# A change to a kernel

A Trainium2 kernel in raw Bass. Each change is traced through the code before it is run; then its result is given, and at the end why.

## The inputs

The reference program's inputs, by name, type and shape:

~~~text
x: float32 [4096, 128]
adj: float32 [4096, 4096]
L0_gnn_W1: float32 [128, 128]
L0_gnn_f1: float32 [4096]
L0_gnn_W2: float32 [128, 128]
L0_gnn_f2: float32 [4096]
L1_gnn_W1: float32 [128, 128]
L1_gnn_W2: float32 [128, 128]
L1_gnn_Wf: float32 [128, 128]
~~~

## The kernel

This version passes the check below. Lines that stand in the diff are not repeated here, as marked.

~~~python
import numpy as np
import concourse.bass as bass
import concourse.mybir as mybir
F32 = mybir.dt.float32
F32R = mybir.dt.float32r
ALU = mybir.AluOpType
ACT = mybir.ActivationFunctionType
P = 128
N = 4096
D = 128
IB = 512
NI = N // IB
RC = IB // P
TC = 2
TW = TC * IB
NT = N // (TC * P)
KEPT = 2
NS = NT - KEPT
LEAD = 3
RING = 7
# ... lines 21 to 28 stand in the diff
    place = [(base + 31) // 32 * 32]
    def sb(name, free, dtype, at=None):
        if at is None:
            at = place[0]
            place[0] += -(-free * 4 // 32) * 32
        return nc.alloc_sbuf_tensor_at(name, [P, free], dtype, offset=at), at
    v = [[None, None], [None, None]]
    v[0][0], _ = sb("v_even_high", N, F32R)
    v[0][1], _ = sb("v_even_low", N, F32R)
    v[1][0], odd_at = sb("v_odd_high", N, F32R)
    v[1][1], odd_low_at = sb("v_odd_low", N, F32R)
    x_t, _ = sb("x_t", N, F32, odd_at)
    tanh_tiles, _ = sb("tanh_tiles", TANHS * TW, F32, odd_at)
    late_tiles, _ = sb("late_tiles", KEPT * TW, F32, odd_low_at)
    kept, kept_at = sb("kept", NI * KEPT * TW, F32)
    kept_r, _ = sb("kept_r", NI * KEPT * TW, F32R, kept_at)
    KB = KEPT * TW
    H4_HIGH, H4_LOW, H3, RESIDUAL = 0, IB, 2 * IB, 3 * IB
    ring, _ = sb("ring", RING * TW, F32)
    high, _ = sb("high", SPLITS * TW, F32R)
    low, _ = sb("low", SPLITS * TW, F32R)
    h3_high, _ = sb("h3_high", 2 * IB, F32R)
    h3_low, _ = sb("h3_low", 2 * IB, F32R)
    out_t, _ = sb("out_t", IB, F32)
    rows, _ = sb("rows", IB, F32)
    x1_t, _ = sb("x1_t", IB, F32)
    w, _ = sb("w", 5 * D, F32)
    filt, _ = sb("filt", 2 * NI * RC, F32)
    ident, _ = sb("ident", P, F32)
    stats, _ = sb("stats", RC * 6, F32)
    moments, _ = sb("moments", RC * 2, F32)
    variance, _ = sb("variance", RC, F32)
    rstd, _ = sb("rstd", RC, F32)
    power, _ = sb("power", RC, F32)
    minus, _ = sb("minus", RC, F32)
    shift, _ = sb("shift", RC, F32)
    assert place[0] <= nc.sbuf_usable_end, (place[0], nc.sbuf_usable_end)
    acc = nc.alloc_psum_tensor("acc", [P, 2 * IB], F32)
    score = nc.alloc_psum_tensor("score", [P, 2 * TW], F32)
    small = nc.alloc_psum_tensor("small", [P, IB], F32)
    small2 = nc.alloc_psum_tensor("small2", [P, IB], F32)
    sem = {}
    for name in (
        "weights_loaded", "late_loaded", "x_loaded", "stored",
        "tile_used", "rows_ready", "x1t_ready", "h34_ready", "score_ready",
        "high_ready", "out_t_ready", "v_high_ready", "x1t_copied", "h3_copied", "h4_high_ready",
        "h3_high_ready", "tanh_ready", "norm_ready",
        "low_ready", "rows_taken", "v_low_ready", "stats_ready", "stats_seen", "moments_ready", "variance_ready",
        "h4_low_ready", "signed_ready", "last_norm_ready",
        "power_ready", "pool_low_ready", "rstd_ready", "partial_ready", "residual_ready", "h3_low_ready", "shift_ready", "minus_ready",
    ):
# ... lines 80 to 89 stand in the diff
        return late_tiles[:, (t - NS) * TW:(t - NS + 1) * TW]
    def split_slot(buffer, t):
        return buffer[:, (t % SPLITS) * TW:(t % SPLITS + 1) * TW]
    def tanh_slot(t):
# ... lines 94 to 99 stand in the diff
        return buffer[:, bass.ds(block * KB + part, IB)]
    def chunk(c):
        return slice(c * D, (c + 1) * D)
# ... lines 103 to 142 stand in the diff
                              x_rows[bass.ds(I * P, P), :]).then_inc(sem["x_loaded"], 16)
        def store_rows(J):
            sp.wait_ge(sem["norm_ready"], NI + J + 1)
            nc.sync.dma_start(out[bass.ds(J * P, P), :], rows[:, :]).then_inc(sem["stored"], 16)
        sp.sem_inc(sem["stored"], 16)
        nc.sync.dma_start(w[:, :], weights[:, :]).then_inc(sem["weights_loaded"], 16)
        nc.sync.dma_start(filt[:, :], filters[:, :]).then_inc(sem["weights_loaded"], 16)
        nc.sync.dma_start(ident[:, :], identity[:, :]).then_inc(sem["weights_loaded"], 16)
# ... lines 151 to 235 stand in the diff
            if q < LAST:
                pe.wait_ge(sem["rows_taken"], J + NI * (q + 1))
            if q == 3:
                if not (isinstance(J, int) and J == 0):
                    pe.wait_ge(sem["v_low_ready"], J + NI * LAST)
            if q == LAST:
                pe.wait_ge(sem["rows_taken"], J + NI * (q + 1))
                pe.wait_ge(sem["v_low_ready"], NI * (LAST + 1))
            for c in range(RC):
                if q == 1:
                    last = nc.tensor.matmul(small[:, chunk(c)], lhsT=out_t[:, c * P:(c + 1) * P],
                                            rhs=weight(W2), start=True, stop=True)
                else:
                    last = nc.tensor.transpose(small[:, chunk(c)], out_t[:, c * P:(c + 1) * P], ident[:, :])
            last.then_inc(sem["rows_ready"], 1)
        def transposed_x1(J):
            pe.wait_ge(sem["norm_ready"], J + 1)
            for c in range(RC):
                last = nc.tensor.transpose(small2[:, c * P:(c + 1) * P], rows[:, chunk(c)], ident[:, :])
            last.then_inc(sem["x1t_ready"], 1)
        def scores_operands(J):
            pe.wait_ge(sem["x1t_copied"], J + 1)
            nc.tensor.matmul(small[:, :], lhsT=weight(W3), rhs=x1_t[:, :], start=True, stop=True)
            nc.tensor.matmul(small2[:, :], lhsT=weight(W4), rhs=x1_t[:, :],
                             start=True, stop=True).then_inc(sem["h34_ready"], 1)
        def value_rows(J):
            pe.wait_ge(sem["h3_copied"], J + 1)
            for c in range(RC):
                last = nc.tensor.matmul(small[:, chunk(c)], lhsT=x1_t[:, c * P:(c + 1) * P],
                                        rhs=weight(WF), start=True, stop=True)
            last.then_inc(sem["rows_ready"], 1)
        def epilogue(q, J, t, at):
            if t == at["transpose"]:
                transposed_rows(q, J)
            if q == 3 and t == at["transpose2"]:
                transposed_x1(J)
            if q == 3 and t == at["project"]:
                scores_operands(J)
            if q == 3 and t == at["project2"]:
                value_rows(J)
        def scores(I, t):
            if not (isinstance(I, int) and I == 0 and t < 2):
                pe.wait_ge(sem["tanh_ready"], I * NT + (t - 1))
            for c in range(TC):
                J = t * TC + c
                g, r = J // RC, J % RC
                at = g * KB + r * P
                h4_high = kept_r[:, at + H4_HIGH:at + H4_HIGH + P]
                h4_low = kept_r[:, at + H4_LOW:at + H4_LOW + P]
                z = score[:, (t % 2) * TW + c * IB:(t % 2) * TW + (c + 1) * IB]
                b_high, b_low = (buf[:, bass.ds((I % 2) * IB, IB)] for buf in (h3_high, h3_low))
                nc.tensor.matmul(z, lhsT=h4_high, rhs=b_high, start=True, stop=False)
                nc.tensor.matmul(z, lhsT=h4_high, rhs=b_low, start=False, stop=False)
                last = nc.tensor.matmul(z, lhsT=h4_low, rhs=b_high, start=False, stop=True)
# ... lines 290 to 312 stand in the diff
        for t in range(NT - LEAD):
            if (t + LEAD) % TC == 0:
                pe.wait_ge(sem["h4_low_ready"], (t + LEAD) // TC + 1)
            scores(0, t + LEAD)
            if t % TC == 0:
                pe.wait_ge(sem["v_low_ready"], LAST * NI + t // TC + 1)
            product(LAST, 0, t)
            epilogue(3, NI - 1, t, CLOSE)
        with pe.Fori(0, NI - 1) as J:
            pe.wait_ge(sem["h3_low_ready"], J + 2)
            pe.wait_ge(sem["v_low_ready"], (LAST + 1) * NI)
            for t in range(LEAD):
                scores(J + 1, t)
                product(LAST, J, NT - LEAD + t)
            for t in range(NT - LEAD):
                scores(J + 1, t + LEAD)
                product(LAST, J + 1, t)
                epilogue(LAST, J, t, CLOSE)
        for t in range(NT - LEAD, NT):
            product(LAST, NI - 1, t)
# ... lines 333 to 366 stand in the diff
                src = small[:, :]
            else:
                act.wait_ge(sem["rows_taken"], J + (NI + q * NI + 1))
                src = rows[:, :]
            nc.scalar.copy(group(v[(q + 1) % 2][0], J), src).then_inc(sem["v_high_ready"], 1)
        def norm(q, J):
            n = J + (NI if q == LAST else 0)
            act.wait_ge(sem["shift_ready"], n + 1)
            for c in range(RC):
                last = nc.scalar.activation(rows[:, chunk(c)], rows[:, chunk(c)], ACT.Identity,
                                            bias=shift[:, c:c + 1], scale=rstd[:, c:c + 1])
            last.then_inc(sem["norm_ready"], 1)
        def copy_x1t(J):
            act.wait_ge(sem["x1t_ready"], J + 1)
            nc.scalar.copy(x1_t[:, :], small2[:, :]).then_inc(sem["x1t_copied"], 1)
        def copy_h34(J):
            act.wait_ge(sem["h34_ready"], J + 1)
            nc.scalar.copy(kept_part(kept, J, H3), small[:, :]).then_inc(sem["h3_copied"], 1)
            nc.scalar.copy(kept_part(kept_r, J, H4_HIGH), small2[:, :]).then_inc(sem["h4_high_ready"], 1)
        def hf_high(J):
            act.wait_ge(sem["rows_ready"], (J + 1) * 2 + LAST * NI)
            nc.scalar.copy(group(v[0][0], J), small[:, :]).then_inc(sem["v_high_ready"], 1)
# ... lines 389 to 397 stand in the diff
                norm(q, J)
            if q == 3 and t == at["x1t"]:
                copy_x1t(J)
            if q == 3 and t == at["project_out"]:
# ... lines 402 to 425 stand in the diff
            split_high(LAST, 0, t)
            epilogue(3, NI - 1, t, CLOSE)
            if t == H3_SPLIT:
                act.wait_ge(sem["h3_copied"], 2)
                h3_split(1, 1)
        with act.Fori(0, NI - 1) as J:
            tanh_of(J + 1, 0)
            split_high(LAST, J, NT - 1)
            for t in range(NT - 1):
                tanh_of(J + 1, t + 1)
                split_high(LAST, J + 1, t)
                epilogue(LAST, J, t, CLOSE)
                if t == H3_SPLIT:
                    h3_split((J + 2) % NI, J % 2)
        split_high(LAST, NI - 1, NT - 1)
# ... lines 441 to 456 stand in the diff
            nc.vector.tensor_tensor(tanh_slot(t), tanh_slot(t), tile_in_last(t),
                                    ALU.mult).then_inc(sem["signed_ready"], 1)
        def scale_rows(q, J):
            dve.wait_ge(sem["rows_ready"], J + (NI + q * NI + 1))
            if not (q == 0 and isinstance(J, int) and J == 0):
                dve.wait_ge(sem["v_high_ready"], J + NI * (q + 1))
            f = filt[:, bass.ds(J * RC + (q // 2) * NI * RC, RC)]
            nc.vector.tensor_tensor(rows[:, :].rearrange("p (c d) -> p c d", c=RC),
                                    small[:, :].rearrange("p (c d) -> p c d", c=RC),
                                    f.rearrange("p (c o) -> p c o", o=1).to_broadcast([P, RC, D]),
                                    ALU.mult).then_inc(sem["rows_taken"], 1)
        def operand_low(q, J):
            dve.wait_ge(sem["v_high_ready"], J + (NI * (q + 1) + 1))
            if q in (0, 2):
                dve.wait_ge(sem["rows_taken"], J + (NI + q * NI + 1))
            src = small if q in (1, 3) else rows
            last = nc.vector.tensor_tensor(group(v[(q + 1) % 2][1], J), src[:, :],
                                           group(v[(q + 1) % 2][0], J), ALU.subtract)
            last.then_inc(sem["v_low_ready"], 1)
            if q == 1:
                dve.wait_ge(sem["v_low_ready"], J + (NI * (q + 1) + 1))
                dve.sem_inc(sem["rows_taken"], 1)
        def add_residual(q, J):
            if q == LAST:
                dve.wait_ge(sem["rows_ready"], J + (NI + q * NI + NI + 1))
                dve.wait_ge(sem["residual_ready"], NI + 1)
                dve.wait_ge(sem["stored"], (J + 1) * 16)
            else:
                dve.wait_ge(sem["rows_ready"], J * 2 + (NI + q * NI + 1))
                dve.wait_ge(sem["x_loaded"], (J + 1) * 16)
                dve.wait_ge(sem["residual_ready"], J + 1)
            nc.vector.tensor_tensor(rows[:, :], small[:, :], kept_part(kept, J, RESIDUAL),
                                    ALU.add).then_inc(sem["rows_taken"], 1)
        def row_stats(q, J):
            dve.wait_ge(sem["rows_taken"], J + (NI + q * NI + 1))
            for c in range(RC):
                last = nc.vector.bn_stats(stats[:, c * 6:(c + 1) * 6], rows[:, chunk(c)])
            last.then_inc(sem["stats_ready"], 1)
        def row_moments(q, J):
            n = J + (NI if q == LAST else 0)
            dve.wait_ge(sem["stats_ready"], n + 1)
            dve.sem_inc(sem["stats_seen"], 1)
            for c in range(RC):
                last = nc.vector.bn_aggr(moments[:, c * 2:(c + 1) * 2], stats[:, c * 6:(c + 1) * 6])
            last.then_inc(sem["moments_ready"], 1)
            dve.wait_ge(sem["moments_ready"], n + 1)
            nc.vector.tensor_scalar(variance[:, :].rearrange("p (c o) -> p c o", o=1),
                                    moments[:, :].rearrange("p (c o) -> p c o", o=2)[:, :, 1:2],
                                    EPS, None, ALU.add).then_inc(sem["variance_ready"], 1)
        def norm_last():
            dve.wait_ge(sem["rstd_ready"], 2 * NI)
            for c in range(RC):
                last = nc.vector.tensor_scalar(rows[:, chunk(c)], rows[:, chunk(c)],
                                               moments[:, c * 2:c * 2 + 1], rstd[:, c:c + 1],
                                               ALU.subtract, ALU.mult)
            last.then_inc(sem["last_norm_ready"], 1)
        def h4_low(J):
            dve.wait_ge(sem["h4_high_ready"], J + 1)
            nc.vector.tensor_tensor(kept_part(kept_r, J, H4_LOW), small2[:, :],
                                    kept_part(kept_r, J, H4_HIGH),
                                    ALU.subtract).then_inc(sem["h4_low_ready"], 1)
        def epilogue(q, J, t, at):
            if q in (0, 2) and t == at["take"]:
                scale_rows(q, J)
            if q in (0, 2) and t == at["split_low"]:
                operand_low(q, J)
            if q == 1 and t == at["split"]:
                operand_low(q, J)
            if q >= 3 and t == at["add"]:
                add_residual(q, J)
            if q >= 3 and t == at["stats"]:
                row_stats(q, J)
            if q >= 3 and t == at["moments"]:
                row_moments(q, J)
            if q == 3 and t == at["h4_low"]:
# ... lines 532 to 555 stand in the diff
            split_low(LAST, 0, t)
            epilogue(3, NI - 1, t, CLOSE)
        with dve.Fori(0, NI - 1) as J:
            signed(J + 1, 0)
            split_low(LAST, J, NT - 1)
            for t in range(NT - 1):
                signed(J + 1, t + 1)
                split_low(LAST, J + 1, t)
                epilogue(LAST, J, t, CLOSE)
        split_low(LAST, NI - 1, NT - 1)
        add_residual(LAST, NI - 1)
        row_stats(LAST, NI - 1)
        row_moments(LAST, NI - 1)
# ... lines 569 to 578 stand in the diff
            nc.gpsimd.tensor_tensor(rstd[:, :], variance[:, :], power[:, :],
                                    ALU.pow).then_inc(sem["rstd_ready"], 1)
        def minus_mean():
            means = moments[:, :].rearrange("p (c o) -> p c o", o=2)[:, :, 0:1]
            nc.gpsimd.tensor_tensor(shift[:, :].rearrange("p (c o) -> p c o", o=1), means,
                                    minus[:, :].rearrange("p (c o) -> p c o", o=1),
                                    ALU.mult).then_inc(sem["minus_ready"], 1)
        def shift_of(n):
            inverse_deviation(n)
            minus_mean()
            pool.wait_ge(sem["rstd_ready"], n)
            pool.wait_ge(sem["minus_ready"], n)
            nc.gpsimd.tensor_tensor(shift[:, :], shift[:, :], rstd[:, :],
                                    ALU.mult).then_inc(sem["shift_ready"], 1)
        def h3_split(I, parity, count):
            pool.wait_ge(sem["h3_high_ready"], count)
            nc.gpsimd.tensor_tensor(h3_low[:, bass.ds(parity * IB, IB)], kept_part(kept, I, H3),
                                    h3_high[:, bass.ds(parity * IB, IB)],
                                    ALU.subtract).then_inc(sem["h3_low_ready"], 1)
        def residual(J):
            pool.wait_ge(sem["v_low_ready"], J + (LAST * NI + 1))
            place = kept_part(kept, J, RESIDUAL)
            nc.gpsimd.tensor_tensor(place, rows[:, :], group(v[0][0], J),
                                    ALU.add).then_inc(sem["partial_ready"], 1)
            pool.wait_ge(sem["partial_ready"], J + 1)
            nc.gpsimd.tensor_tensor(place, place, group(v[0][1], J),
                                    ALU.add).then_inc(sem["residual_ready"], 1)
        nc.gpsimd.memset(power[:, :], -0.5).then_inc(sem["power_ready"], 1)
# ... lines 607 to 618 stand in the diff
        h3_split(1, 1, 2)
        residual(NI - 1)
        with pool.Fori(0, NI - 1) as J:
            shift_of(J + (NI + 1))
            h3_split((J + 2) % NI, J % 2, J + 3)
        inverse_deviation(2 * NI)
    block.__exit__(None, None, None)
def kernel(x, adj, L0_gnn_W1, L0_gnn_f1, L0_gnn_W2, L0_gnn_f2, L1_gnn_W1, L1_gnn_W2, L1_gnn_Wf):
    import concourse.bacc as bacc
    from concourse.bass_utils import run_bass_kernel_spmd
    x, adj = np.asarray(x), np.asarray(adj)
    tiles = adj.reshape(NI, IB, NT, TC, P).transpose(0, 2, 4, 3, 1).reshape(NI * NT * P, TW)
    arrays = {
        "adj": tiles,
        "x_rows": x.reshape(NI, RC, P, D).transpose(0, 2, 1, 3).reshape(NI * P, IB),
        "x_cols": x.T,
        "weights": np.concatenate([np.asarray(L0_gnn_W1), np.asarray(L0_gnn_W2), np.asarray(L1_gnn_W1).T,
                                   np.asarray(L1_gnn_W2).T, np.asarray(L1_gnn_Wf).T], axis=1),
        "filters": np.concatenate([np.asarray(f).reshape(N // P, P).T for f in (L0_gnn_f1, L0_gnn_f2)], axis=1),
        "identity": np.eye(P, dtype=np.float32),
    }
    arrays = {k: np.ascontiguousarray(a) for k, a in arrays.items()}
    nc = bacc.Bacc("TRN2", target_bir_lowering=False, num_devices=1)
    handles = {k: nc.dram_tensor(k, a.shape, F32, kind="ExternalInput").ap() for k, a in arrays.items()}
    out = nc.dram_tensor("out", (NI * P, IB), F32, kind="ExternalOutput").ap()
    build(nc, handles["adj"], handles["x_rows"], handles["x_cols"], handles["weights"],
          handles["filters"], handles["identity"], out)
    result = run_bass_kernel_spmd(nc, [arrays], core_ids=[0])
    got = result.results[0]["out"]
    return got.reshape(NI, P, RC, D).transpose(0, 2, 1, 3).reshape(N, D)
~~~

## The check

Each version is built for the chip and then run in the instruction-level simulator with its race detector on. The run must end, and the outputs must be finite and agree with the reference within bounds. A version can fail by a data race, a semaphore race, a deadlock, NaN or inf, wrong values, a read of memory that it has not written, or a refusal by the build. The simulator fills memory that was never written with NaN and refuses most reads of bytes that still belong to an earlier tile.

## Change 1, to the kernel above

~~~diff
--- before.py
+++ after.py
@@ -21,8 +21,10 @@
 SPLITS = 4
 TANHS = 4
 POOL_PASS = 3
-POOL_TILES = (5, 11)
+POOL_STEPS = (5, 11)
 LAST = 4
+SHORT = 6
+NSHORT = NT // 2
 EPS = 1e-5
 def build(nc, adj, x_rows, x_cols, weights, filters, identity, out):
     base = nc.sbuf_base
@@ -80,10 +82,16 @@
         sem[name] = nc.alloc_semaphore(name)
     ring_loaded = [nc.alloc_semaphore(f"ring_loaded{s}") for s in range(RING)]
     xt_loaded = [nc.alloc_semaphore(f"xt_loaded{g}") for g in range(NI)]
-    def tile_in(t, block):
-        if t < NS:
-            return ring[:, (t % RING) * TW:(t % RING + 1) * TW]
-        return kept[:, bass.ds(block * KB + (t - NS) * TW, TW)]
+    def tile_at(n, short=False):
+        if short:
+            return KEPT + RING + n if n < NSHORT - 1 else KEPT - 1
+        return KEPT + n if n < NS else n - NS
+    EARLY_STEPS = tuple(n for n in range(NT) if tile_at(n) not in [tile_at(k, True) for k in range(NSHORT)])
+    EARLY_GROUPS = max(tile_at(n) for n in EARLY_STEPS) * TC // RC + 1
+    def tile_in(n, block, short=False):
+        if n < (NSHORT - 1 if short else NS):
+            return ring[:, (n % RING) * TW:(n % RING + 1) * TW]
+        return kept[:, bass.ds(block * KB + tile_at(n, short) * TW, TW)]
     def tile_in_last(t):
         if t < NS:
             return ring[:, (t % RING) * TW:(t % RING + 1) * TW]
@@ -94,6 +102,8 @@
         return tanh_tiles[:, (t % TANHS) * TW:(t % TANHS + 1) * TW]
     def bank(block):
         return acc[:, bass.ds((block % 2) * IB, IB)]
+    def early_bank(block):
+        return score[:, bass.ds(block * IB - SHORT * IB, IB)]
     def group(buffer, g):
         return buffer[:, bass.ds(g * IB, IB)]
     def kept_part(buffer, block, part):
@@ -103,40 +113,56 @@
     def weight(k):
         return w[:, k * D:(k + 1) * D]
     W1, W2, W3, W4, WF = range(5)
-    def wait_tile_loaded(eng, b, t):
-        eng.wait_ge(ring_loaded[t % RING], (b * 2 + (t // RING + 1)) * 16)
-    def pool_tiles(q):
-        return POOL_TILES if q == POOL_PASS else ()
-    def wait_low(eng, q, I, t):
-        if t < 0:
-            I, t = I - 1, t + NT
+    def tiles_before(q, I, short=False):
+        if short:
+            return I * NSHORT + (NI * NT + SHORT * (NT - NSHORT))
+        return I * NT + (q * NI * NT - (NI - SHORT) * (NT - NSHORT) * (q > 1))
+    def wait_tile_loaded(eng, q, I, n, short=False):
+        if short:
+            fills = I + (NI * 2 + SHORT + 1)
+        else:
+            fills = I * 2 + (q * NI * 2 - (NI - SHORT) * (q > 1) + n // RING + 1)
+        eng.wait_ge(ring_loaded[n % RING], fills * 16)
+    def pool_steps(q):
+        return POOL_STEPS if q == POOL_PASS else ()
+    def wait_low(eng, q, I, n, short=False):
+        if n < 0 and not short:
+            I, n = I - 1, n + NT
             if isinstance(I, int) and I < 0:
                 q, I = q - 1, NI - 1
-        helped = pool_tiles(q)
-        if t in helped:
-            eng.wait_ge(sem["pool_low_ready"], I * len(helped) + (helped.index(t) + 1))
+        helped = pool_steps(q)
+        if n in helped:
+            eng.wait_ge(sem["pool_low_ready"], I * len(helped) + (helped.index(n) + 1))
         else:
-            before = NI * (NT * q - (len(POOL_TILES) if q > POOL_PASS else 0))
-            eng.wait_ge(sem["low_ready"],
-                        I * (NT - len(helped)) + (before + t + 1 - sum(k <= t for k in helped)))
+            if short:
+                before = tiles_before(q, I, True)
+            else:
+                before = I * (NT - len(helped)) + (tiles_before(q, 0) - NI * len(POOL_STEPS) * (q > POOL_PASS))
+            eng.wait_ge(sem["low_ready"], before + (n + 1 - sum(k <= n for k in helped)))
     AHEAD = dict(evacuate=3, transpose=1, take=5, split=6, split_low=7, add=4, stats=5, moments=6,
                  norm=8, transpose2=7, x1t=10, project=9, project_out=12, project2=11, h4_low=13,
                  hf=14, hf_low=15)
     CLOSE = dict(evacuate=1, transpose=2, add=4, stats=5, moments=6, norm=9, transpose2=9, x1t=10,
                  project=10, project_out=11, project2=11, h4_low=11, hf=12, hf_low=12)
+    FIRST_GROUP = tile_at(0) * TC // RC
     H3_SPLIT = 10
     block = nc.Block()
     block.__enter__()
     @block.sync
     def _(sp):
-        def load_tile(row, t):
-            nc.sync.dma_start(ring[:, (t % RING) * TW:(t % RING + 1) * TW],
-                              adj[bass.ds((row * NT + t) * P, P), :]).then_inc(ring_loaded[t % RING], 16)
-        def wait_slot(q, I, t):
-            wait_low(sp, q, I, t - RING if t >= RING else t - RING - KEPT)
-        def load_pair(buffer, offset, row):
+        def load_tile(row, n, tile):
+            nc.sync.dma_start(ring[:, (n % RING) * TW:(n % RING + 1) * TW],
+                              adj[bass.ds((row * NT + tile) * P, P), :]).then_inc(ring_loaded[n % RING], 16)
+        def wait_slot(q, I, n, short=False):
+            if short:
+                wait_low(sp, q, I, n - NSHORT, True)
+            elif q == 2 and isinstance(I, int) and n < RING:
+                wait_low(sp, 1, NI - 1, n, True)
+            else:
+                wait_low(sp, q, I, n - RING if n >= RING else n - RING - KEPT)
+        def load_pair(buffer, offset, row, tile):
             dst = buffer[:, bass.ds(offset, KB)].rearrange("p (t n) -> p t n", t=KEPT)
-            src = adj[bass.ds((row * NT + NS) * P, KEPT * P), :].rearrange("(t p) n -> p t n", p=P)
+            src = adj[bass.ds((row * NT + tile) * P, KEPT * P), :].rearrange("(t p) n -> p t n", p=P)
             nc.sync.dma_start(dst, src).then_inc(sem["late_loaded"], 16)
         def load_x(I):
             nc.sync.dma_start(kept_part(kept, I, RESIDUAL),
@@ -151,85 +177,98 @@
         def load_x_t(g):
             nc.sync.dma_start(x_t[:, g * IB:(g + 1) * IB],
                               x_cols[:, g * IB:(g + 1) * IB]).then_inc(xt_loaded[g], 16)
-        load_x_t(0)
-        for t in range(NS):
-            if t >= RING:
-                wait_low(sp, 0, 0, t - RING)
-            load_tile(0, t)
-            if t + 1 < NI:
-                load_x_t(t + 1)
-            if t == RING:
-                load_pair(kept, 0, 0)
+        load_x_t(FIRST_GROUP)
+        for n in range(NS):
+            if n >= RING:
+                wait_slot(0, 0, n)
+            load_tile(0, n, tile_at(n))
+            if n + 1 < NI:
+                load_x_t((FIRST_GROUP + n + 1) % NI)
+            if n == RING:
+                load_pair(kept, 0, 0, 0)
         with sp.Fori(1, NI) as I:
-            for t in range(NS):
-                wait_slot(0, I, t)
-                load_tile(I, t)
-                if t == RING:
+            for n in range(NS):
+                wait_slot(0, I, n)
+                load_tile(I, n, tile_at(n))
+                if n == RING:
                     sp.wait_ge(sem["late_loaded"], I * 16)
-                    load_pair(kept, I * KB, I)
-        for q in (1, 2):
-            for t in range(NS):
-                wait_slot(q, 0, t)
-                load_tile(0, t)
-            with sp.Fori(1, NI) as I:
-                for t in range(NS):
-                    wait_slot(q, I, t)
-                    load_tile(I, t)
-        for t in range(NS):
-            wait_slot(3, 0, t)
-            load_tile(0, t)
-        with sp.Fori(1, NI) as I:
-            for t in range(NS):
-                wait_slot(3, I, t)
-                load_tile(I, t)
-                if t == RING:
-                    wait_low(sp, 3, I, -1)
-                    load_x(I - 1)
-        for t in range(NS):
-            if t >= RING:
-                sp.wait_ge(sem["signed_ready"], t - RING + 1)
+                    load_pair(kept, I * KB, I, 0)
+        for q in range(1, LAST):
+            for n in range(NS):
+                wait_slot(q, 0, n)
+                load_tile(0, n, tile_at(n))
+            with sp.Fori(1, SHORT if q == 1 else NI) as I:
+                for n in range(NS):
+                    wait_slot(q, I, n)
+                    load_tile(I, n, tile_at(n))
+                    if q == 3 and n == RING:
+                        wait_low(sp, 3, I, -1)
+                        load_x(I - 1)
+            if q == 1:
+                with sp.Fori(SHORT, NI) as I:
+                    for n in range(NSHORT - 1):
+                        wait_slot(q, I, n, True)
+                        load_tile(I, n, tile_at(n, True))
+        for n in range(NS):
+            if n >= RING:
+                sp.wait_ge(sem["signed_ready"], n - RING + 1)
             else:
-                wait_slot(LAST, 0, t)
-            load_tile(0, t)
-            if t == RING:
+                wait_slot(LAST, 0, n)
+            load_tile(0, n, n)
+            if n == RING:
                 wait_low(sp, LAST, 0, -1)
                 load_x(NI - 1)
-            if t == RING + 1:
-                sp.wait_ge(sem["tile_used"], LAST * NI * NT)
-                load_pair(late_tiles, 0, 0)
+            if n == RING + 1:
+                sp.wait_ge(sem["tile_used"], tiles_before(LAST, 0))
+                load_pair(late_tiles, 0, 0, NS)
         with sp.Fori(1, NI) as I:
-            for t in range(NS):
+            for n in range(NS):
                 sp.wait_ge(sem["signed_ready"],
-                           I * NT + (t - RING + 1 if t >= RING else t - RING + 1 - KEPT))
-                load_tile(I, t)
-                if t == RING + 1:
+                           I * NT + (n - RING + 1 if n >= RING else n - RING + 1 - KEPT))
+                load_tile(I, n, n)
+                if n == RING + 1:
                     sp.wait_ge(sem["signed_ready"], I * NT)
-                    load_pair(late_tiles, 0, I)
-                if t == NS - 2:
+                    load_pair(late_tiles, 0, I, NS)
+                if n == NS - 2:
                     store_rows(I - 1)
         sp.wait_ge(sem["last_norm_ready"], 1)
         nc.sync.dma_start(out[(NI - 1) * P:NI * P, :], rows[:, :]).then_inc(sem["stored"], 16)
         sp.wait_ge(sem["stored"], (NI + 1) * 16)
     @block.tensor
     def _(pe):
-        def project_x(g):
+        def project_x(k):
+            g = (FIRST_GROUP + k) % NI
             pe.wait_ge(xt_loaded[g], 16)
-            if g:
-                pe.wait_ge(sem["v_low_ready"], g)
+            if k:
+                pe.wait_ge(sem["v_low_ready"], k)
             for c in range(RC):
                 last = nc.tensor.matmul(small[:, chunk(c)], lhsT=x_t[:, g * IB + c * P:g * IB + (c + 1) * P],
                                         rhs=weight(W1), start=True, stop=True)
             last.then_inc(sem["rows_ready"], 1)
-        def product(q, I, t):
-            wait_low(pe, q, I, t)
+        def add_tile(operand, total, n, tile, begin, end):
             for c in range(TC):
-                J = t * TC + c
-                v_high, v_low = (v[q % 2][half][:, J * D:(J + 1) * D] for half in (0, 1))
-                a_high, a_low = (split_slot(buf, t)[:, c * IB:(c + 1) * IB] for buf in (high, low))
-                nc.tensor.matmul(bank(I), lhsT=v_high, rhs=a_high, start=J == 0, stop=False)
-                nc.tensor.matmul(bank(I), lhsT=v_high, rhs=a_low, start=False, stop=False)
-                last = nc.tensor.matmul(bank(I), lhsT=v_low, rhs=a_high, start=False,
-                                        stop=J == NT * TC - 1)
+                J = tile * TC + c
+                v_high, v_low = (v[operand][half][:, J * D:(J + 1) * D] for half in (0, 1))
+                a_high, a_low = (split_slot(buf, n)[:, c * IB:(c + 1) * IB] for buf in (high, low))
+                nc.tensor.matmul(total, lhsT=v_high, rhs=a_high, start=begin and c == 0, stop=False)
+                nc.tensor.matmul(total, lhsT=v_high, rhs=a_low, start=False, stop=False)
+                last = nc.tensor.matmul(total, lhsT=v_low, rhs=a_high, start=False,
+                                        stop=end and c == TC - 1)
+            return last
+        def product(q, I, n):
+            wait_low(pe, q, I, n)
+            tile = n if q == LAST else tile_at(n)
+            last = add_tile(q % 2, bank(I), n, tile, n == 0, n == NT - 1)
+            last.then_inc(sem["tile_used"], 1)
+        def product_and_early(I, n):
+            wait_low(pe, 0, I, n)
+            last = add_tile(0, bank(I), n, tile_at(n), n == 0, n == NT - 1)
+            if n in EARLY_STEPS:
+                last = add_tile(1, early_bank(I), n, tile_at(n), n == 0, False)
+            last.then_inc(sem["tile_used"], 1)
+        def short_product(I, n):
+            wait_low(pe, 1, I, n, True)
+            last = add_tile(1, early_bank(I), n, tile_at(n, True), False, n == NSHORT - 1)
             last.then_inc(sem["tile_used"], 1)
         def transposed_rows(q, J):
             pe.wait_ge(sem["out_t_ready"], J + (q * NI + 1))
@@ -290,23 +329,36 @@
             last.then_inc(sem["score_ready"], 1)
         pe.wait_ge(sem["weights_loaded"], 3 * 16)
         project_x(0)
-        for t in range(NT):
-            if t % TC == 0:
-                if t // TC + 1 < NI:
-                    project_x(t // TC + 1)
-                pe.wait_ge(sem["v_low_ready"], t // TC + 1)
-            product(0, 0, t)
-        for q in range(LAST):
-            if q:
-                for t in range(NT):
-                    if t % TC == 0:
-                        pe.wait_ge(sem["v_low_ready"], q * NI + t // TC + 1)
-                    product(q, 0, t)
-                    epilogue(q - 1, NI - 1, t, AHEAD)
-            with pe.Fori(0, NI - 1) as J:
-                for t in range(NT):
-                    product(q, J + 1, t)
-                    epilogue(q, J, t, AHEAD)
+        for n in range(NT):
+            if n % TC == 0:
+                if n // TC + 1 < NI:
+                    project_x(n // TC + 1)
+                pe.wait_ge(sem["v_low_ready"], n // TC + 1)
+            product(0, 0, n)
+        with pe.Fori(0, SHORT - 1) as J:
+            for n in range(NT):
+                product(0, J + 1, n)
+                epilogue(0, J, n, AHEAD)
+        pe.wait_ge(sem["v_low_ready"], NI + EARLY_GROUPS)
+        with pe.Fori(SHORT - 1, NI - 1) as J:
+            for n in range(NT):
+                product_and_early(J + 1, n)
+                epilogue(0, J, n, AHEAD)
+        for q in range(1, LAST):
+            for n in range(NT):
+                if n < NS and n % TC == 0:
+                    pe.wait_ge(sem["v_low_ready"], q * NI + FIRST_GROUP + n // TC + 1)
+                product(q, 0, n)
+                epilogue(q - 1, NI - 1, n, AHEAD)
+            with pe.Fori(0, (SHORT if q == 1 else NI) - 1) as J:
+                for n in range(NT):
+                    product(q, J + 1, n)
+                    epilogue(q, J, n, AHEAD)
+            if q == 1:
+                with pe.Fori(SHORT - 1, NI - 1) as J:
+                    for n in range(NSHORT):
+                        short_product(J + 1, n)
+                        epilogue(q, J, n, AHEAD)
         pe.wait_ge(sem["h3_low_ready"], 1)
         for t in range(LEAD):
             scores(0, t)
@@ -333,34 +385,33 @@
         transposed_rows(LAST, NI - 1)
     @block.scalar
     def _(act):
-        def split_high(q, I, t):
-            b = I + q * NI
+        def split_high(q, I, n, short=False):
             if q == LAST:
-                act.wait_ge(sem["signed_ready"], I * NT + (t + 1))
-                src = tanh_slot(t)
-            elif t < NS:
-                wait_tile_loaded(act, b, t)
-                src = tile_in(t, I)
+                act.wait_ge(sem["signed_ready"], I * NT + (n + 1))
+                src = tanh_slot(n)
             else:
-                if q == 0 and t == NS:
+                if n < (NSHORT - 1 if short else NS):
+                    wait_tile_loaded(act, q, I, n, short)
+                elif q == 0 and n == NS:
                     act.wait_ge(sem["late_loaded"], (I + 1) * 16)
-                src = tile_in(t, I)
-            if not (q == 0 and isinstance(I, int) and t < SPLITS):
-                act.wait_ge(sem["tile_used"], b * NT + (t + 1 - SPLITS))
-            nc.scalar.copy(split_slot(high, t), src).then_inc(sem["high_ready"], 1)
+                src = tile_in(n, I, short)
+            if not (q == 0 and isinstance(I, int) and n < SPLITS):
+                act.wait_ge(sem["tile_used"],
+                            tiles_before(q, I, short) + (n + 1 - SPLITS))
+            nc.scalar.copy(split_slot(high, n), src).then_inc(sem["high_ready"], 1)
         def tanh_of(I, t):
             act.wait_ge(sem["score_ready"], I * NT + (t + 1))
             if not (isinstance(I, int) and I == 0 and t < TANHS):
                 wait_low(act, LAST, I, t - TANHS)
             nc.scalar.activation(tanh_slot(t), score[:, (t % 2) * TW:(t % 2 + 1) * TW], ACT.Tanh,
                                  scale=-0.5).then_inc(sem["tanh_ready"], 1)
-        def evacuate(q, J):
-            act.wait_ge(sem["tile_used"], J * NT + (q * NI + 1) * NT)
+        def evacuate(q, J, short=False):
+            act.wait_ge(sem["tile_used"], tiles_before(q, J, short) + (NSHORT if short else NT))
             if not (q == 0 and isinstance(J, int) and J == 0):
                 act.wait_ge(sem["rows_ready"],
                             {3: J * 2 + (NI + q * NI), LAST: J + (NI + q * NI + NI)}.get(q, J + (NI + q * NI)))
             func = ACT.Relu if q == 1 else ACT.Copy
-            nc.scalar.activation(out_t[:, :], bank(J), func).then_inc(sem["out_t_ready"], 1)
+            nc.scalar.activation(out_t[:, :], early_bank(J) if short else bank(J), func).then_inc(sem["out_t_ready"], 1)
         def operand_high(q, J):
             if q == 1:
                 act.wait_ge(sem["rows_ready"], J + (NI + q * NI + 1))
@@ -389,9 +440,9 @@
         def h3_split(I, parity):
             nc.scalar.copy(h3_high[:, bass.ds(parity * IB, IB)],
                            kept_part(kept, I, H3)).then_inc(sem["h3_high_ready"], 1)
-        def epilogue(q, J, t, at):
+        def epilogue(q, J, t, at, short=False):
             if t == at["evacuate"]:
-                evacuate(q, J)
+                evacuate(q, J, short)
             if q < 3 and t == (at["take"] if q == 1 else at["split"]):
                 operand_high(q, J)
             if q >= 3 and t == at["norm"]:
@@ -402,24 +453,30 @@
                 copy_h34(J)
             if q == 3 and t == at["hf"]:
                 hf_high(J)
-        for t in range(NT):
-            if t % TC == 0:
-                g = t // TC
-                act.wait_ge(sem["rows_ready"], g + 1)
-                nc.scalar.copy(group(v[0][0], g), small[:, :]).then_inc(sem["v_high_ready"], 1)
-            split_high(0, 0, t)
+        for n in range(NT):
+            if n % TC == 0:
+                k = n // TC
+                act.wait_ge(sem["rows_ready"], k + 1)
+                nc.scalar.copy(group(v[0][0], (FIRST_GROUP + k) % NI), small[:, :]).then_inc(
+                    sem["v_high_ready"], 1)
+            split_high(0, 0, n)
         for q in range(LAST):
             if q:
-                for t in range(NT):
-                    split_high(q, 0, t)
-                    epilogue(q - 1, NI - 1, t, AHEAD)
-            with act.Fori(0, NI - 1) as J:
-                for t in range(NT):
-                    split_high(q, J + 1, t)
-                    epilogue(q, J, t, AHEAD)
+                for n in range(NT):
+                    split_high(q, 0, n)
+                    epilogue(q - 1, NI - 1, n, AHEAD, q == 2)
+            with act.Fori(0, (SHORT if q == 1 else NI) - 1) as J:
+                for n in range(NT):
+                    split_high(q, J + 1, n)
+                    epilogue(q, J, n, AHEAD)
+            if q == 1:
+                for J in range(SHORT - 1, NI - 1):
+                    for n in range(NSHORT):
+                        split_high(q, J + 1, n, True)
+                        epilogue(q, J, n, AHEAD, J >= SHORT)
         act.wait_ge(sem["h3_copied"], 1)
         h3_split(0, 0)
-        act.wait_ge(sem["tile_used"], LAST * NI * NT)
+        act.wait_ge(sem["tile_used"], tiles_before(LAST, 0))
         tanh_of(0, 0)
         for t in range(NT - 1):
             tanh_of(0, t + 1)
@@ -441,16 +498,16 @@
         evacuate(LAST, NI - 1)
     @block.vector
     def _(dve):
-        def split_low(q, I, t):
-            if t in pool_tiles(q):
+        def split_low(q, I, n, short=False):
+            if n in pool_steps(q):
                 return
-            dve.wait_ge(sem["high_ready"], I * NT + (q * NI * NT + t + 1))
-            src = tanh_slot(t) if q == LAST else tile_in(t, I)
-            nc.vector.tensor_tensor(split_slot(low, t), src, split_slot(high, t),
+            dve.wait_ge(sem["high_ready"], tiles_before(q, I, short) + (n + 1))
+            src = tanh_slot(n) if q == LAST else tile_in(n, I, short)
+            nc.vector.tensor_tensor(split_slot(low, n), src, split_slot(high, n),
                                     ALU.subtract).then_inc(sem["low_ready"], 1)
         def signed(I, t):
             if t < NS:
-                wait_tile_loaded(dve, I + LAST * NI, t)
+                wait_tile_loaded(dve, LAST, I, t)
             elif t == NS:
                 dve.wait_ge(sem["late_loaded"], (I + (NI + 1)) * 16)
             dve.wait_ge(sem["tanh_ready"], I * NT + (t + 1))
@@ -532,24 +589,30 @@
                 h4_low(J)
             if q == 3 and t == at["hf_low"]:
                 operand_low(q, J)
-        for t in range(NT):
-            if t % TC == 0:
-                g = t // TC
-                dve.wait_ge(sem["v_high_ready"], g + 1)
+        for n in range(NT):
+            if n % TC == 0:
+                k = n // TC
+                g = (FIRST_GROUP + k) % NI
+                dve.wait_ge(sem["v_high_ready"], k + 1)
                 nc.vector.tensor_tensor(group(v[0][1], g), small[:, :], group(v[0][0], g),
                                         ALU.subtract).then_inc(sem["v_low_ready"], 1)
-            split_low(0, 0, t)
+            split_low(0, 0, n)
         dve.wait_ge(sem["v_low_ready"], NI)
         dve.sem_inc(sem["rows_taken"], NI)
         for q in range(LAST):
             if q:
-                for t in range(NT):
-                    split_low(q, 0, t)
-                    epilogue(q - 1, NI - 1, t, AHEAD)
-            with dve.Fori(0, NI - 1) as J:
-                for t in range(NT):
-                    split_low(q, J + 1, t)
-                    epilogue(q, J, t, AHEAD)
+                for n in range(NT):
+                    split_low(q, 0, n)
+                    epilogue(q - 1, NI - 1, n, AHEAD)
+            with dve.Fori(0, (SHORT if q == 1 else NI) - 1) as J:
+                for n in range(NT):
+                    split_low(q, J + 1, n)
+                    epilogue(q, J, n, AHEAD)
+            if q == 1:
+                with dve.Fori(SHORT - 1, NI - 1) as J:
+                    for n in range(NSHORT):
+                        split_low(q, J + 1, n, True)
+                        epilogue(q, J, n, AHEAD)
         signed(0, 0)
         for t in range(NT - 1):
             signed(0, t + 1)
@@ -569,10 +632,9 @@
         norm_last()
     @block.gpsimd
     def _(pool):
-        def split_low(q, I, t):
-            pool.wait_ge(sem["high_ready"], I * NT + (q * NI * NT + t + 1))
-            src = tanh_slot(t) if q == LAST else tile_in(t, I)
-            nc.gpsimd.tensor_tensor(split_slot(low, t), src, split_slot(high, t),
+        def split_low(q, I, n):
+            pool.wait_ge(sem["high_ready"], tiles_before(q, I) + (n + 1))
+            nc.gpsimd.tensor_tensor(split_slot(low, n), tile_in(n, I), split_slot(high, n),
                                     ALU.subtract).then_inc(sem["pool_low_ready"], 1)
         def inverse_deviation(n):
             pool.wait_ge(sem["variance_ready"], n)
@@ -607,12 +669,12 @@
         nc.gpsimd.memset(minus[:, :], -1.0).then_inc(sem["power_ready"], 1)
         pool.wait_ge(sem["power_ready"], 2)
         pool.sem_inc(sem["residual_ready"], 1)
-        for t in pool_tiles(3):
-            split_low(3, 0, t)
+        for n in POOL_STEPS:
+            split_low(3, 0, n)
         with pool.Fori(0, NI - 1) as J:
-            split_low(3, J + 1, POOL_TILES[0])
+            split_low(3, J + 1, POOL_STEPS[0])
             shift_of(J + 1)
-            split_low(3, J + 1, POOL_TILES[1])
+            split_low(3, J + 1, POOL_STEPS[1])
             residual(J)
         h3_split(0, 0, 1)
         shift_of(NI)
~~~

### Trace

1. Hunks in order.
 - Constants: `POOL_STEPS`, `SHORT = 6`, `NSHORT = 8`.
 - Helpers: `tile_at`, `EARLY_STEPS`, `EARLY_GROUPS`, a new `tile_in`; `early_bank` in PSUM `score`.
 - Counts: `tiles_before`, `wait_tile_loaded`, `wait_low`; semaphores `tile_used`, `low_ready`, `high_ready`, `ring_loaded`.
 - SP: tile order 2..15, then kept tiles 0, 1; seven loads per short block; last pass in natural order.
 - PE: `project_x` from group 1; `product_and_early`, `short_product`, new waits on `v_low_ready`.
 - ACT: `split_high`, `evacuate` with `short`; blocks 6 and 7 of pass 1 unrolled.
 - DVE and Pool: group rotation, short loop, new counts.

2. Tile maps. With NT=16, NS=14, KEPT=2, RING=7, `tile_at(n)` gives 2..15 for n=0..13, then 0 and 1. Short: n=0..6 gives 9..15, n=7 gives 1. `EARLY_STEPS` is n=0..6 (tiles 2..8) and n=14 (tile 0). Early plus short covers each of the 16 tiles once. `tile_in(7, block, True)` reads `kept` at `block * KB + TW`; `load_pair(kept, I * KB, I, 0)` put tiles 0 and 1 there, so this is tile 1. Matches.

3. Are early operands written in time? Tile 8 uses J=16, 17, hence group 4; `EARLY_GROUPS = 5`. PE waits `v_low_ready` >= 8+5=13 before block 6. Those increments come from `operand_low(0, J)` for J=0..4, the last at DVE step 7 of block 5. PE has issued all of block 5, including `transposed_rows(0, 4)` at step 1, so nothing circular arises. The low half is written after `v_high_ready`, so both halves are present.

4. Does x_t, which shares `odd_at`, survive? Group 0 of x is now projected last, k=7, at PE step 12 of block 0. `operand_high(0, 0)` writes those bytes only after `rows_taken` >= 9, which follows `rows_ready` >= 9, incremented by PE after block 0. Ordered. Loads run groups 1..7, 0, each with its own `xt_loaded[g]`.

5. Block 0 of pass 0: n=0, 1 are tiles 2, 3, group 1, k=0; n=12 is tile 14, group 7, k=6; n=14 is tile 0, group 0, k=7. The wait `n // TC + 1` equals k+1. Later passes wait `q*8 + 1 + n//2 + 1`: n=0 gives q*8+2 (groups 0, 1), n=12 gives q*8+8, and n=14 needs no more. Group 7 arrives from the DVE at step 6 or 7, which needs only `tile_used` of step 3 or earlier; PE reaches step 12 without it.

6. `tile_used`. Pass 1 starts at 128; blocks 0..5 end at 224. Short: 8I+176 gives 224 at I=6, 232 at I=7, ending at 240. `tiles_before(2, 0)` = 256-16 = 240; `tiles_before(4, 0)` = 496. `product_and_early` increments once, on its last matmul; the Trainium skill (TensorE) states that matmuls start and complete in program order, so one increment covers both sums. Eight short steps keep the modulo-4 split slots in phase: at I=7, n=0 the wait is 229, step 4 of block 6, the same slot 0.

7. Ring fills. Pass 0 gives 16 per slot, six blocks of pass 1 give 12: 28. Short I=6 expects 6+23=29, I=7 expects 30. Pass 2 starts at 32-2=30, so it expects 31. Last pass: 64-2=62 before, and 16+14+16+16=62. Agrees.

8. Can a short load overwrite a live slot? At I=6, slot n was last read at step n+7 of block 5, count 128+80+n+8 = 216+n. The wait is 224+(n-8)+1 = 217+n, one step stricter, on a split that depends on no short load (n=6 asks for 223, within block 5). At I=7: 232+n-7 = 225+n, exactly step n of block 6. Pass 2, n<7: 233+n, step n of block 7. For n=7 it asks for step 0 of the same block. Closed at all three borders.

9. Pool counts. Pass 3 begins at `low_ready` 368, adds 112, ends at 480; `wait_low(LAST, 0, 0)` uses 496-16+1 = 481. A wait with n+7=11 in pass 3, I=7 goes to `pool_low_ready` >= 16, the 16th increment. Right.

10. Does a short block contain its whole epilogue? Pass-1 steps are transpose 1, evacuate 3, take 5, split 6, all below 8. PE at step 1 waits for `out_t_ready`, while ACT evacuates after `split_high` of step 3, whose wait is `tiles_before + 0`. That is already reached, so no cycle.

11. Which bank is evacuated? In ACT's unrolled loop J=5 passes `J >= SHORT` false and reads `bank(5)`, tile_used 128+80+16=224. J=6 reads `early_bank(6)` at 232. J=7 comes in pass 2 block 0 with `q == 2` true, at 240. Block 2.0 writes acc bank 0, last evacuated for block 4; block 2.1 writes acc bank 1, and PE has by then seen `out_t_ready` for J=5.

12. PSUM collisions and written-bits. `early_bank(6)` and `early_bank(7)` are columns 0..511 and 512..1023 of `score`, separate 2 KiB banks. The first early matmul has start at n=0, c=0; short matmuls all have start False, so they add. The Trainium skill (PSUM) says `first_mm` clears the whole bank. Does any other start hit these two banks in between? Passes 0 to 3 otherwise write `acc`, `small` and `small2`; `scores` begins only before the last pass, after PE has waited for the evacuations through `out_t_ready`. While ACT reads score bank 0 in block 7, PE writes bank 1. No clash.

13. The dynamic address `block * IB - SHORT * IB` with block=J+1 is 0 at J=5 and 512 at J=6. The value is legal; how the builder bounds a negative constant term is not printed. It stays a small risk.

14. Operand lifetime. `short_product` reads v[1] to the end of pass 1; `operand_high(2, 0)` rewrites it only in pass 2 block 1, behind `rows_ready` from PE. Pass 1 outputs go to v[0], whose pass 0 reads are over. The pass 0 early reads of groups 0..4 do not meet the writes of groups 5 and up.

15. Last pass. `product(LAST)` uses tile n; SP loads tile n, and `late_tiles` gets tiles 14 and 15 after `tile_used` >= 496, when v_odd_low is no longer read. `kept` steps 14, 15 of pass 3 precede `load_x`, which waits for step 15 of the earlier block. Natural group waits `t // TC + 1` fit.

16. No fault was found. The riskiest new access is the short accumulation onto `early_bank` across a whole pass boundary; it is closed by `begin` False in `short_product`, by the absence of other writers to those banks and by the 232/240 evacuation counts. The forecast is a pass.

Verdict before the run: it passes the check (chance of passing: 88 in 100).

### Result

The version passed the check.

## Why change 1 passed

A near version failed with a data race:

~~~text
RaceCondition: Single-core race (core 0)
WRITE(ring_58) without proper synchronization with prior op READ(ring_58) which is DVE instruction #263, but this WRITE is only synchronized with DVE instructions through #262. The current op is SDMA packets on HWDGE queue of SP (qSPDynamicHW) engines 0,1,2,3,4,5,6,7,8,9,10,11,12,13,14,15 (#229 on engine 0).
Prior Instruction I-4959 : DVE TensorTensor wait:S[high_ready]>=R[DVE_tmp_4956] out=[dt.float32r@low_60_set:[[4096, 128], [1, 1024]]] in=[dt.float32@ring_58_set:[[7168, 128], [1, 1024]], dt.float32r@high_59_set:[[4096, 128], [1, 1024]]] op=AluOpType.subtract  update:S[low_ready]++1
[cut]
~~~

From that version to this one:

~~~diff
--- before.py
+++ after.py
@@ -131,6 +131,4 @@
             if isinstance(I, int) and I < 0:
                 q, I = q - 1, NI - 1
-                if q == 1:
-                    n, short = n - (NT - NSHORT), True
         helped = pool_steps(q)
         if n in helped:
@@ -159,4 +157,6 @@
             if short:
                 wait_low(sp, q, I, n - NSHORT, True)
+            elif q == 2 and isinstance(I, int) and n < RING:
+                wait_low(sp, 1, NI - 1, n, True)
             else:
                 wait_low(sp, q, I, n - RING if n >= RING else n - RING - KEPT)
~~~

The easiest place to break is the border from pass 1's last short block to pass 2. That block puts only `NSHORT - 1` = 7 tiles in the ring and one in `kept`, so slot n is last read at short step n, which is 8 steps before load n of the next block. The usual distance `n - RING - KEPT` is 9.

`elif q == 2 and isinstance(I, int) and n < RING:` calls `wait_low(sp, 1, NI - 1, n, True)`. With `tiles_before(1, 7, True)` = 232 it waits for `low_ready` >= 233 + n, exactly the split that reads the slot.

The near version let `wait_low` convert the index. n - 9 + 16 = n + 7, less `NT - NSHORT` = 8, is n - 1, so the wait was 232 + n. For n = 0 that is the last split of block 6, while the load overwrites slot 0, still to be read at step 0 of block 7. The message fits: the prior op is a DVE subtract reading `ring_58` and updating `low_ready`, #263, and the SP DMA is ordered only through #262, one short. That the pair is n = 0 is likely; the message does not name the tile step.

The deciding rule comes from the code's counts and the message: the load must wait for the slot's last reader.

On a chip. No chip run of this version is shown, and a pass in the simulator leaves that open.

The trace in hindsight. The forecast was right. Step 8 decided it: "Pass 2, n<7: 233+n, step n of block 7" recounts as 232 + n + 1, and the near version's race is one below that count. Its other borders also recount, 217 + n against the needed 216 + n, and 225 + n. Step 16 ranks the `early_bank` accumulation above this border as the riskiest access; the near run shows how small the border's margin is. The result settles step 13's doubt for the build and simulator: the offset `block * IB - SHORT * IB` was accepted.

To carry over. When some blocks of a ring-buffered loop become shorter or keep a different number of tiles outside the ring, recount the slot-reuse wait at each border between block kinds, because the reuse distance (here 8 instead of 9) comes from the block being left.
